# A change to a kernel

A Trainium2 kernel in raw Bass. Each change is traced through the code before it is run; then its result is given, and at the end why.

## The inputs

From the reference program:

~~~python
kernel_name = 'mk_xattn_ffn_d1_seqx_r4_ac5f2b'
~~~

The reference program's inputs, by name, type and shape:

~~~text
x: float32 [128, 128, 256]
ctx_1024: float32 [128, 128, 256]
L0_xattn_Wq: float32 [256, 256]
L0_xattn_bq: float32 [256]
L0_xattn_Wkv: float32 [256, 512]
L0_xattn_bkv: float32 [512]
L0_xattn_Wo: float32 [256, 256]
L0_xattn_bo: float32 [256]
L0_ffn_w_router: float32 [256]
L0_ffn_w_block: float32 [256, 256]
~~~

## The kernel

This version passes the check below.

~~~python
from contextlib import ExitStack
import concourse.bass as bass
from concourse import mybir
def cross_attention_routed_ffn(
    nc: bass.Bass,
    x: bass.AP,
    ctx_in: bass.AP,
    w_q: bass.AP,
    b_q: bass.AP,
    w_kv: bass.AP,
    b_kv: bass.AP,
    w_o: bass.AP,
    b_o: bass.AP,
    w_router: bass.AP,
    w_block: bass.AP,
    out: bass.AP,
):
    f32 = mybir.dt.float32
    f32r = mybir.dt.float32r
    ALU = mybir.AluOpType
    ACT = mybir.ActivationFunctionType
    AX = mybir.AxisListType
    B, T, E = x.shape
    H = 16
    D = E // H
    P = 128
    C = E // P
    J = 4
    KEEP = int(T * 0.75)
    DROP = T - KEEP
    EPS = 1e-5
    LOWEST = -3.4028234663852886e38
    SCALE = 1.0 / D ** 0.5
    assert T == P and E == C * P and B % 16 == 0 and DROP % 8 == 0
    BODY = 16
    GROUP = 8
    DVE_SUMS = 1
    ZW = E + 2
    ctx = ExitStack()
    with ctx:
        def sb(name, shape, dt=f32):
            return ctx.enter_context(nc.sbuf_tensor(name, shape, dt))
        def sem(name):
            return ctx.enter_context(nc.semaphore(name))
        x_sb = sb("x_sb", [P, 8, E])
        c_sb = sb("c_sb", [P, 8, E])
        xb_sb = sb("xb_sb", [P, 8, E])
        xhat = sb("xhat", [P, 2, E])
        t_hi = sb("t_hi", [P, 4, 2, C, 2 * T], f32r)
        t_lo = sb("t_lo", [P, 4, 2, C, 2 * T], f32r)
        q_raw = sb("q_raw", [P, C, 2, T])
        q_eo = sb("q_eo", [P, 2, C, 2, 2, T])
        k_sb = sb("k_sb", [P, 2, C, 2 * T])
        v_sb = sb("v_sb", [P, 2, E])
        v_pad = sb("v_pad", [P, 2, H // 2, 2, 2 * D])
        e_sb = sb("e_sb", [P, 2, J, C, 2, T])
        o_sb = sb("o_sb", [P, 2, E])
        x1_sb = sb("x1_sb", [P, 4, E])
        y_sb = sb("y_sb", [P, 16, E])
        yt_sb = sb("yt_sb", [P, 2, E])
        z_sb = sb("z_sb", [P, 16, ZW])
        s_sb = sb("s_sb", [P, 16, E])
        w_hi = {n: sb(f"w_{n}_hi", [P, C, E], f32r) for n in "qkv"}
        w_lo = {n: sb(f"w_{n}_lo", [P, C, E], f32r) for n in "qkv"}
        w_o_sb = sb("w_o_sb", [P, C, E])
        w_z_sb = sb("w_z_sb", [P, C, ZW])
        bq_sb = sb("bq_sb", [P, C])
        bk_sb = sb("bk_sb", [P, C])
        bv_sb = sb("bv_sb", [P, E])
        bo_sb = sb("bo_sb", [P, E])
        ident = sb("ident", [P, P])
        head_mask = sb("head_mask", [P, 2])
        eps_sb = sb("eps_sb", [P, 1])
        minus_half = sb("minus_half", [P, 1])
        st1 = sb("st1", [P, 2, 6])
        mv1 = sb("mv1", [P, 4, 2])
        ve1 = sb("ve1", [P, 4])
        rstd1 = sb("rstd1", [P, 4])
        st2 = sb("st2", [P, 2, 6])
        mv2 = sb("mv2", [P, 4, 2])
        ve2 = sb("ve2", [P, 4])
        rstd2 = sb("rstd2", [P, 4])
        neg_max = sb("neg_max", [P, 2, H])
        sums = sb("sums", [P, 2, H])
        recip = sb("recip", [P, 2, H])
        fence_sb = sb("fence_sb", [1, 3])
        cand = sb("cand", [GROUP, T])
        top8 = sb("top8", [GROUP, 8])
        keep_row = sb("keep_row", [GROUP, T])
        keep_col = sb("keep_col", [P, 2, GROUP])
        raw = z_sb[:, :, :].rearrange("p b e -> p (b e)")
        raw_w, at = {}, 0
        for n in "qkv":
            raw_w[n] = raw[:, at:at + C * E].rearrange("p (c e) -> p c e", c=C)
            at += C * E
        ps_s = ctx.enter_context(nc.psum_tensor("ps_s", [P, J, C, 2, T], f32))
        ps_a = ctx.enter_context(nc.psum_tensor("ps_a", [P, 512], f32))
        ps_y = ctx.enter_context(nc.psum_tensor("ps_y", [P, 512], f32))
        ps_attn, ps_proj = ps_a[:, 0:E], ps_a[:, E:2 * E]
        ps_vy = ps_y[:, 0:E]
        ps_cand, ps_keep = ps_y[0:GROUP, E:E + T], ps_y[:, E + T:E + T + GROUP]
        ps_t = ctx.enter_context(nc.psum_tensor("ps_t", [P, 512], f32))
        ps_q = ctx.enter_context(nc.psum_tensor("ps_q", [P, 512], f32))
        x_in = [sem(f"x_in{i}") for i in range(8)]
        c_in = [sem(f"c_in{i}") for i in range(8)]
        stored = [sem(f"stored{i}") for i in range(4)]
        w_in = {n: sem(f"w_{n}_in") for n in "qkvoz"}
        b_in = sem("b_in")
        const_ready = sem("const_ready")
        mask_step = sem("mask_step")
        v_pad_zero = sem("v_pad_zero")
        parity_ready = sem("parity_ready")
        head_mask_ready = sem("head_mask_ready")
        w_hi_ready = {n: sem(f"w_{n}_hi_ready") for n in "qkv"}
        w_lo_ready = {n: sem(f"w_{n}_lo_ready") for n in "qkv"}
        st1_ready, mv1_ready, ve1_ready, rstd1_ready = sem("st1_r"), sem("mv1_r"), sem("ve1_r"), sem("rstd1_r")
        st2_ready, mv2_ready, ve2_ready, rstd2_ready = sem("st2_r"), sem("mv2_r"), sem("ve2_r"), sem("rstd2_r")
        xhat_ready = sem("xhat_ready")
        xb_ready = sem("xb_ready")
        t_mm = sem("t_mm")
        t_hi_ready = sem("t_hi_ready")
        t_lo_ready = sem("t_lo_ready")
        q_mm = sem("q_mm")
        q_raw_ready = sem("q_raw_ready")
        q_eo_ready = sem("q_eo_ready")
        k_mm = sem("k_mm")
        k_ready = sem("k_ready")
        s_mm = [sem(f"s_mm{j}") for j in range(J)]
        max_ready = [sem(f"max_ready{j}") for j in range(J)]
        exp_ready = [sem(f"exp_ready{j}") for j in range(J)]
        sum_ready = sem("sum_ready")
        recip_ready = sem("recip_ready")
        v_mm = sem("v_mm")
        v_ready = sem("v_ready")
        v_pad_ready = sem("v_pad_ready")
        a_mm = sem("a_mm")
        o_ready = sem("o_ready")
        o_mm = sem("o_mm")
        x1_ready = sem("x1_ready")
        y_ready = sem("y_ready")
        y_mm = sem("y_mm")
        yt_ready = sem("yt_ready")
        z_mm = sem("z_mm")
        z_ready = sem("z_ready")
        s_ready = sem("s_ready")
        gelu_ready = sem("gelu_ready")
        d_ready = sem("d_ready")
        score_mm = sem("score_mm")
        cand_ready = sem("cand_ready")
        top_found = sem("top_found")
        top_dropped = sem("top_dropped")
        keep_row_ready = sem("keep_row_ready")
        keep_mm = sem("keep_mm")
        keep_col_ready = sem("keep_col_ready")
        final_ready = sem("final_ready")
        block = ctx.enter_context(nc.Block())
        class Slot:
            def __init__(self, eng, i, u, values):
                self.eng, self.i, self.u, self.values = eng, i, u, values
            def has(self, lag, count=1):
                if not isinstance(self.i, int):
                    return True
                b = BODY * self.i + self.u + lag
                return 0 <= b and b + count <= B
            def at(self, n):
                return isinstance(self.i, int) and BODY * self.i + self.u == n
            def after(self, n):
                return isinstance(self.i, int) and BODY * self.i + self.u > n
            def rows(self, dram, lag, count):
                b = self.u + lag
                view = dram.rearrange("(n b) t e -> n t b e", b=BODY)
                return view[self.i + b // BODY, :, b % BODY:b % BODY + count, :]
            def value(self, k):
                if isinstance(self.i, int):
                    assert BODY * self.i + k > 0
                    return min(BODY * self.i + k, B)
                assert BODY + k > 0
                if k not in self.values:
                    self.values[k] = self.eng.snap(self.i * BODY + k)
                return self.values[k]
            def upto(self, lag):
                return self.value(self.u + lag + 1)
            def dma(self, lag, per):
                return (self.u + lag) % 16 // per
            def landed(self, lag):
                return self.value((self.u + lag) // 16 * 16 + 16)
        def run(eng, slot, first, last):
            n = B // BODY
            for u in range(first, BODY):
                slot(Slot(eng, 0, u, {}))
            with eng.Fori(1, n - 1) as i:
                values = {}
                for u in range(BODY):
                    slot(Slot(eng, i, u, values))
            for u in range(last - (n - 1) * BODY):
                slot(Slot(eng, n - 1, u, {}))
        def group_at(s, phase, lag):
            return s.u % GROUP == phase and s.has(-lag, GROUP)
        WEIGHTS = (("q", -4), ("k", -3), ("v", -2))
        FIRST, LAST = -6, B + 10
        @block.sync
        def _(sp):
            def load(s):
                if s.u % 2 == 0 and s.has(10):
                    if s.has(3):
                        sp.wait_ge(xhat_ready, s.upto(3))
                    if s.has(3):
                        sp.wait_ge(xb_ready, s.upto(3))
                    if s.has(3):
                        sp.wait_ge(t_mm, s.upto(3))
                    r = (s.u + 10) % 8
                    n = ((s.u + 10) // 2) % 8
                    sp.dma_start(x_sb[:, r:r + 2, :], s.rows(x, 10, 2)).then_inc(x_in[n], 16)
                    sp.dma_start(c_sb[:, r:r + 2, :], s.rows(ctx_in, 10, 2)).then_inc(c_in[n], 16)
            for u in (-10, -8):
                load(Slot(sp, 0, u, {}))
            for n, src in (("q", w_q), ("k", w_kv[:, 0:E])):
                sp.dma_start(raw_w[n], src.rearrange("(c p) e -> p c e", p=P)).then_inc(w_in[n], 16)
            with nc.allow_non_contiguous_dma(reason="vectors of 256 elements, once"):
                sp.dma_start(bq_sb[:, :], b_q.rearrange("(c p) -> p c", p=P)).then_inc(b_in, 16)
                sp.dma_start(bk_sb[:, :], b_kv[0:E].rearrange("(c p) -> p c", p=P)).then_inc(b_in, 16)
            sp.dma_start(bv_sb[:, :], b_kv[E:2 * E].rearrange("(a e) -> a e", a=1).to_broadcast([P, E])).then_inc(b_in, 16)
            sp.dma_start(bo_sb[:, :], b_o.rearrange("(a e) -> a e", a=1).to_broadcast([P, E])).then_inc(b_in, 16)
            load(Slot(sp, 0, -6, {}))
            sp.dma_start(raw_w["v"], w_kv[:, E:2 * E].rearrange("(c p) e -> p c e", p=P)).then_inc(w_in["v"], 16)
            sp.dma_start(w_o_sb[:, :, :], w_o.rearrange("(c p) e -> p c e", p=P)).then_inc(w_in["o"], 16)
            sp.dma_start(w_z_sb[:, :, 0:E], w_block.rearrange("(c p) e -> p c e", p=P)).then_inc(w_in["z"], 16)
            with nc.allow_non_contiguous_dma(reason="a vector of 256 elements, once"):
                sp.dma_start(w_z_sb[:, :, E:E + 1], w_router.rearrange("(c p a) -> p c a", p=P, a=1)).then_inc(w_in["z"], 16)
            def slot(s):
                load(s)
                for phase, lag in ((0, 16), (2, 14)):
                    if s.u % GROUP == phase and s.has(-lag, 4):
                        sp.wait_ge(final_ready, s.upto(3 - lag))
                        r = (s.u - lag) % 16
                        sp.dma_start(s.rows(out, -lag, 4),
                                     s_sb[:, r:r + 4, :]).then_inc(stored[(r // 4) % 4], 16)
            run(sp, slot, -4, LAST + 3)
            for n in range(4):
                sp.wait_ge(stored[n], B)
        @block.tensor
        def _(pe):
            pe.wait_ge(const_ready, 1)
            def three_terms(dst, lhs, rhs):
                terms = [(a, b) for a, b in ((0, 0), (1, 0), (0, 1))]
                for c in range(C):
                    for n, (a, b) in enumerate(terms):
                        last = nc.tensor.matmul(dst, lhs(a, c), rhs(b, c), start=(c == 0 and n == 0),
                                                stop=(c == C - 1 and n == len(terms) - 1))
                return last
            def full_terms(dst, lhs, rhs):
                for c in range(C):
                    last = nc.tensor.matmul(dst, lhs(c), rhs(c), start=(c == 0), stop=(c == C - 1))
                return last
            def scores(s):
                if not s.has(0):
                    return
                r2, h = (s.u // 2) % 2, s.u % 2
                if h == 0:
                    pe.wait_ge(q_eo_ready, s.upto(1))
                    pe.wait_ge(k_ready, s.upto(1))
                if s.has(-1):
                    for j in range(J):
                        pe.wait_ge(exp_ready[j], s.upto(-1))
                for c in range(C):
                    for j in range(J):
                        rows = slice(32 * j, 32 * j + 32)
                        mm = nc.tensor.matmul(ps_s[:, j, c, :, :], k_sb[rows, r2, c, h * T:(h + 1) * T],
                                              q_eo[rows, r2, c, h, :, :], start=True, stop=True)
                        if c == C - 1:
                            mm.then_inc(s_mm[j], 1)
            def transpose_inputs(s):
                if not s.has(4):
                    return
                pe.wait_ge(xhat_ready, s.upto(4))
                if s.u % 2 == 0:
                    pe.wait_ge(c_in[s.dma(4, 2)], s.landed(4))
                if s.has(3):
                    pe.wait_ge(t_lo_ready, s.upto(3))
                if s.has(-4):
                    pe.wait_ge(z_ready, s.upto(-4))
                for kind in range(2):
                    for c in range(C):
                        src = (xhat[:, s.u % 2, c * P:(c + 1) * P] if kind == 0
                               else c_sb[:, (s.u + 4) % 8, c * P:(c + 1) * P])
                        n = kind * C + c
                        mm = nc.tensor.transpose(ps_t[:, n * T:(n + 1) * T], src, ident[:, :])
                mm.then_inc(t_mm, 1)
            def values(s):
                if not s.has(0):
                    return
                if s.has(-3):
                    pe.wait_ge(yt_ready, s.upto(-3))
                if group_at(s, 3, 11):
                    pe.wait_ge(cand_ready, s.upto(-4))
                if group_at(s, 6, 14):
                    pe.wait_ge(keep_col_ready, s.upto(-7))
                if s.at(0):
                    pe.wait_ge(w_lo_ready["v"], 1)
                pair, h = (s.u // 2) % 4, s.u % 2
                three_terms(ps_vy,
                            lambda a, c: (t_hi, t_lo)[a][:, pair, 1, c, h * T:(h + 1) * T],
                            lambda a, c: (w_hi, w_lo)[a]["v"][:, c, :]).then_inc(v_mm, 1)
            def block_product(s):
                if not s.has(-3):
                    return
                pe.wait_ge(yt_ready, s.upto(-3))
                pe.wait_ge(t_lo_ready, s.upto(4))
                if s.at(3):
                    pe.wait_ge(w_in["z"], 32)
                full_terms(ps_t[:, 0:ZW],
                           lambda c: yt_sb[:, (s.u - 3) % 2, c * T:(c + 1) * T],
                           lambda c: w_z_sb[:, c, :]).then_inc(z_mm, 1)
            def attention(s):
                if not s.has(-1):
                    return
                r = (s.u - 1) % 2
                pe.wait_ge(v_pad_ready, s.upto(-1))
                if s.has(-2):
                    pe.wait_ge(x1_ready, s.upto(-2))
                for c in range(C):
                    for par in range(2):
                        for j in range(J):
                            mm = nc.tensor.matmul(ps_attn[32 * j:32 * j + 32, c * T:(c + 1) * T],
                                                  v_pad[:, r, c * J + j, par, :], e_sb[:, r, j, c, par, :],
                                                  start=(par == 0), stop=(par == 1))
                mm.then_inc(a_mm, 1)
            def queries_or_keys(s):
                kind, lag = (0, 3) if s.u % 2 == 1 else (1, 2)
                if not s.has(lag):
                    return
                pair = ((s.u + lag) // 2) % 4
                if kind == 0:
                    pe.wait_ge(t_lo_ready, s.upto(4))
                    if s.has(2):
                        pe.wait_ge(k_ready, s.upto(2))
                else:
                    pe.wait_ge(q_raw_ready, s.upto(3))
                w = "qk"[kind]
                if s.at(-3) or s.at(-2):
                    pe.wait_ge(w_lo_ready[w], 1)
                for m in range(C):
                    mm = three_terms(ps_q[:, m * 2 * T:(m + 1) * 2 * T],
                                     lambda a, c: (w_hi, w_lo)[a][w][:, c, m * P:(m + 1) * P],
                                     lambda a, c: (t_hi, t_lo)[a][:, pair, kind, c, :])
                mm.then_inc((q_mm, k_mm)[kind], 2)
            def projection(s):
                if not s.has(-1):
                    return
                pe.wait_ge(o_ready, s.upto(-1))
                if s.at(1):
                    pe.wait_ge(w_in["o"], 16)
                full_terms(ps_proj,
                           lambda c: o_sb[:, (s.u - 1) % 2, c * T:(c + 1) * T],
                           lambda c: w_o_sb[:, c, :]).then_inc(o_mm, 1)
            def transpose_y(s):
                if not s.has(-2):
                    return
                pe.wait_ge(y_ready, s.upto(-2))
                pe.wait_ge(v_ready, s.upto(0))
                for c in range(C):
                    mm = nc.tensor.transpose(ps_vy[:, c * T:(c + 1) * T], y_sb[:, (s.u - 2) % 16, c * P:(c + 1) * P], ident[:, :])
                mm.then_inc(y_mm, 1)
            def router(s):
                if group_at(s, 2, 10):
                    pe.wait_ge(z_ready, s.upto(-3))
                    pe.wait_ge(v_ready, s.upto(0))
                    r = (s.u - 10) % 16
                    nc.tensor.transpose(ps_cand, z_sb[:, r:r + GROUP, E], ident[:, :]).then_inc(score_mm, 8)
                if group_at(s, 5, 13):
                    pe.wait_ge(keep_row_ready, s.upto(-6))
                    pe.wait_ge(v_ready, s.upto(0))
                    nc.tensor.transpose(ps_keep, keep_row[:, :], ident[0:GROUP, 0:GROUP]).then_inc(keep_mm, 8)
            def slot(s):
                scores(s)
                transpose_inputs(s)
                attention(s)
                values(s)
                block_product(s)
                queries_or_keys(s)
                projection(s)
                router(s)
                transpose_y(s)
            run(pe, slot, FIRST, LAST)
        @block.scalar
        def _(act):
            def weights_high(s):
                for n, first in WEIGHTS:
                    if s.at(first):
                        act.wait_ge(w_in[n], 16)
                        nc.scalar.copy(w_hi[n][:, :, :], raw_w[n]).then_inc(w_hi_ready[n], 1)
            def exps(s, j):
                if not s.has(0):
                    return
                r = s.u % 2
                act.wait_ge(max_ready[j], s.upto(0))
                if j == 0 and s.has(-2):
                    act.wait_ge(a_mm, s.upto(-2))
                    act.wait_ge(recip_ready, s.upto(-2))
                for c in range(C):
                    for par in range(2):
                        h = c * 2 * J + 2 * j + par
                        extra = {} if j == DVE_SUMS else {"accum_out": sums[:, r, h:h + 1]}
                        last = nc.scalar.activation(e_sb[:, r, j, c, par, :], ps_s[:, j, c, par, :], ACT.Exp,
                                                    bias=neg_max[:, r, h:h + 1], **extra)
                last.then_inc(exp_ready[j], 1)
            def y_copy(s):
                if s.has(-3):
                    act.wait_ge(y_mm, s.upto(-3))
                    if s.has(-5):
                        act.wait_ge(z_mm, s.upto(-5))
                    nc.scalar.copy(yt_sb[:, (s.u - 3) % 2, :], ps_vy).then_inc(yt_ready, 1)
            def inputs_high(s):
                if s.has(4):
                    act.wait_ge(t_mm, s.upto(4))
                    if s.has(-4):
                        act.wait_ge(v_mm, s.upto(-4))
                    pair, h = ((s.u + 4) // 2) % 4, s.u % 2
                    nc.scalar.copy(t_hi[:, pair, :, :, h * T:(h + 1) * T].rearrange("p k c t -> p (k c) t"),
                                   ps_t[:, :].rearrange("p (n t) -> p n t", t=T)).then_inc(t_hi_ready, 1)
            def keys(s):
                if s.u % 2 == 1 and s.has(1):
                    act.wait_ge(k_mm, s.upto(2))
                    if s.has(-2):
                        act.wait_ge(s_mm[J - 1], s.upto(-2))
                    if s.at(-1):
                        act.wait_ge(b_in, 64)
                    for c in range(C):
                        last = nc.scalar.activation(k_sb[:, ((s.u + 1) // 2) % 2, c, :], ps_q[:, c * 2 * T:(c + 1) * 2 * T],
                                                    ACT.Identity, bias=bk_sb[:, c:c + 1])
                    last.then_inc(k_ready, 2)
            def attention_copy(s):
                if s.has(-1):
                    act.wait_ge(a_mm, s.upto(-1))
                    if s.has(-3):
                        act.wait_ge(o_mm, s.upto(-3))
                    nc.scalar.copy(o_sb[:, (s.u - 1) % 2, :], ps_attn).then_inc(o_ready, 1)
            def product_copy(s):
                if s.has(-3):
                    act.wait_ge(z_mm, s.upto(-3))
                    if s.has(-16):
                        act.wait_ge(final_ready, s.upto(-16))
                    if s.at(3):
                        act.wait_ge(w_lo_ready["v"], 1)
                    nc.scalar.copy(z_sb[:, (s.u - 3) % 16, :], ps_t[:, 0:ZW]).then_inc(z_ready, 1)
            def gelu(s, first, count):
                act.wait_ge(z_ready, s.upto(first + count - 1))
                r = (s.u + first) % 16
                z = z_sb[:, r:r + count, 0:E]
                nc.scalar.activation(z, z, ACT.Gelu_apprx_tanh).then_inc(gelu_ready, count)
            def slot(s):
                weights_high(s)
                keys(s)
                y_copy(s)
                if s.at(B):
                    gelu(s, -GROUP, 5)
                inputs_high(s)
                exps(s, 0)
                if s.u % GROUP != 3:
                    attention_copy(s)
                    exps(s, 1)
                    exps(s, 2)
                    product_copy(s)
                    exps(s, 3)
                    if s.at(B) or s.at(B + 1) or s.at(B + 2):
                        gelu(s, -3, 1)
                else:
                    exps(s, 1)
                    attention_copy(s)
                    exps(s, 2)
                    exps(s, 3)
                    product_copy(s)
                    if s.has(-11, GROUP) and not s.at(B + 3):
                        gelu(s, -11, GROUP)
            run(act, slot, FIRST, LAST)
        @block.vector
        def _(dve):
            nc.vector.memset(v_pad[:, :, :, :, :], 0.0).then_inc(v_pad_zero, 1)
            dve.wait_ge(const_ready, 1)
            nc.vector.tensor_reduce(head_mask[:, :], ident[:, :].rearrange("p (g q d) -> p q g d", q=2, d=D), AX.XY,
                                    ALU.add).then_inc(parity_ready, 1)
            dve.wait_ge(parity_ready, 1)
            nc.vector.tensor_scalar(head_mask[:, :], head_mask[:, :], SCALE, None, ALU.mult).then_inc(head_mask_ready, 1)
            def weights_low(s):
                for n, first in WEIGHTS:
                    if s.at(first):
                        dve.wait_ge(w_hi_ready[n], 1)
                        nc.vector.tensor_tensor(w_lo[n][:, :, :], raw_w[n], w_hi[n][:, :, :].bitcast(f32),
                                                ALU.subtract).then_inc(w_lo_ready[n], 1)
            def maxima(s, j):
                if not s.has(0):
                    return
                dve.wait_ge(s_mm[j], s.upto(0))
                nc.vector.tensor_reduce(neg_max[:, s.u % 2, :].rearrange("p (c j q) -> p j c q", c=C, j=J)[:, j, :, :],
                                        ps_s[:, j, :, :, :], AX.X, ALU.max, negate=True).then_inc(max_ready[j], 1)
            def residual(s):
                if s.has(-2):
                    dve.wait_ge(o_mm, s.upto(-2))
                    dve.wait_ge(xb_ready, s.upto(-2))
                    if s.has(-6):
                        dve.wait_ge(s_ready, s.upto(-6))
                    nc.vector.tensor_tensor(x1_sb[:, (s.u - 2) % 4, :], ps_proj, xb_sb[:, (s.u - 2) % 8, :],
                                            ALU.add).then_inc(x1_ready, 1)
            def stats2(s):
                if s.has(-2):
                    dve.wait_ge(x1_ready, s.upto(-2))
                    nc.vector.bn_stats(st2[:, (s.u - 2) % 2, :], x1_sb[:, (s.u - 2) % 4, :]).then_inc(st2_ready, 1)
            def aggregate2(s):
                if s.has(-2):
                    dve.wait_ge(st2_ready, s.upto(-2))
                    fence(1)
                    nc.vector.bn_aggr(mv2[:, (s.u - 2) % 4, :], st2[:, (s.u - 2) % 2, :]).then_inc(mv2_ready, 1)
            def norm2(s):
                if s.has(-2):
                    r = (s.u - 2) % 4
                    dve.wait_ge(rstd2_ready, s.upto(-2))
                    if s.has(-16):
                        dve.wait_ge(d_ready, s.upto(-16))
                    if s.has(-16):
                        dve.wait_ge(s_ready, s.upto(-16))
                    nc.vector.tensor_scalar(y_sb[:, (s.u - 2) % 16, :], x1_sb[:, r, :], mv2[:, r, 0:1], rstd2[:, r:r + 1],
                                            ALU.subtract, ALU.mult).then_inc(y_ready, 1)
            def stats1(s):
                if s.has(6):
                    if s.u % 2 == 0:
                        dve.wait_ge(x_in[s.dma(6, 2)], s.landed(6))
                    nc.vector.bn_stats(st1[:, s.u % 2, :], x_sb[:, (s.u + 6) % 8, :]).then_inc(st1_ready, 1)
            def aggregate1(s):
                if s.has(6):
                    dve.wait_ge(st1_ready, s.upto(6))
                    fence(0)
                    nc.vector.bn_aggr(mv1[:, (s.u + 6) % 4, :], st1[:, s.u % 2, :]).then_inc(mv1_ready, 1)
            def norm1(s):
                if s.has(5):
                    r = (s.u + 5) % 4
                    dve.wait_ge(rstd1_ready, s.upto(5))
                    if s.has(3):
                        dve.wait_ge(t_mm, s.upto(3))
                    nc.vector.tensor_scalar(xhat[:, (s.u + 5) % 2, :], x_sb[:, (s.u + 5) % 8, :], mv1[:, r, 0:1],
                                            rstd1[:, r:r + 1], ALU.subtract, ALU.mult).then_inc(xhat_ready, 1)
            def inverse_sums(s):
                if s.has(-1):
                    dve.wait_ge(exp_ready[J - 1], s.upto(-1))
                    dve.wait_ge(sum_ready, s.upto(-1))
                    if s.has(-3):
                        dve.wait_ge(v_pad_ready, s.upto(-3))
                    nc.vector.reciprocal(recip[:, (s.u - 1) % 2, :], sums[:, (s.u - 1) % 2, :]).then_inc(recip_ready, 1)
            def dve_sums(s):
                if s.has(0):
                    dve.wait_ge(exp_ready[DVE_SUMS], s.upto(0))
                    nc.vector.tensor_reduce(
                        sums[:, s.u % 2, :].rearrange("p (c j q) -> p j c q", c=C, j=J)[:, DVE_SUMS, :, :],
                        e_sb[:, s.u % 2, DVE_SUMS, :, :, :], AX.X, ALU.add).then_inc(sum_ready, 1)
            def inputs_low(s):
                if s.has(4):
                    pair, h = ((s.u + 4) // 2) % 4, s.u % 2
                    dve.wait_ge(t_hi_ready, s.upto(4))
                    part = (slice(None), pair, slice(None), slice(None), slice(h * T, (h + 1) * T))
                    nc.vector.tensor_tensor(t_lo[part].rearrange("p k c t -> p (k c) t"),
                                            ps_t[:, :].rearrange("p (n t) -> p n t", t=T),
                                            t_hi[part].rearrange("p k c t -> p (k c) t").bitcast(f32),
                                            ALU.subtract).then_inc(t_lo_ready, 1)
            def queries(s):
                if s.u % 2 == 0 and s.has(2):
                    dve.wait_ge(q_mm, s.upto(3))
                    if s.has(1):
                        dve.wait_ge(q_eo_ready, s.upto(1))
                    if s.at(-2):
                        dve.wait_ge(b_in, 64)
                    nc.vector.tensor_tensor(q_raw[:, :, :, :].rearrange("p c b t -> p c (b t)"),
                                            ps_q[:, :].rearrange("p (c t) -> p c t", c=C),
                                            bq_sb[:, :].rearrange("p (c a) -> p c a", a=1).to_broadcast([P, C, 2 * T]),
                                            ALU.add).then_inc(q_raw_ready, 2)
            def values(s):
                if s.has(0):
                    dve.wait_ge(v_mm, s.upto(0))
                    if s.has(-2):
                        dve.wait_ge(v_pad_ready, s.upto(-2))
                    nc.vector.tensor_tensor(v_sb[:, s.u % 2, :], ps_vy, bv_sb[:, :], ALU.add).then_inc(v_ready, 1)
            def fence(n):
                nc.vector.memset(fence_sb[:, n:n + 1], 0.0)
            def router(s, step):
                phase = (3, 3, 3, 3, 4, 4, 4, 4, 5, 5, 6)[step]
                lag = phase + GROUP
                if not group_at(s, phase, lag):
                    return
                if step == 0:
                    dve.wait_ge(score_mm, s.upto(7 - lag))
                    dve.wait_ge(yt_ready, s.upto(-3))
                    nc.vector.tensor_scalar(cand[:, :], ps_cand[:, ::-1], -1.0, None, ALU.mult).then_inc(cand_ready, 8)
                elif step <= 8:
                    rnd, replace = divmod(step - 1, 2)
                    if replace:
                        dve.wait_ge(top_found, s.upto(2 * rnd + 1 - lag))
                        fence(2)
                        nc.vector.match_replace(cand[:, :], top8[:, :], cand[:, :], LOWEST).then_inc(top_dropped, 2)
                    else:
                        if rnd == 0:
                            dve.wait_ge(cand_ready, s.upto(7 - lag))
                        else:
                            dve.wait_ge(top_dropped, s.upto(2 * rnd - 1 - lag))
                        fence(2)
                        nc.vector.max(top8[:, :], cand[:, :]).then_inc(top_found, 2)
                elif step == 9:
                    dve.wait_ge(top_dropped, s.upto(7 - lag))
                    if s.has(-1 - lag):
                        dve.wait_ge(keep_mm, s.upto(-1 - lag))
                    nc.vector.tensor_scalar(keep_row[:, ::-1], cand[:, :], LOWEST, None, ALU.is_gt).then_inc(keep_row_ready, 8)
                elif step == 10:
                    dve.wait_ge(keep_mm, s.upto(7 - lag))
                    if s.has(-3):
                        dve.wait_ge(yt_ready, s.upto(-3))
                    nc.vector.tensor_copy(keep_col[:, ((s.u - lag) // 8) % 2, :], ps_keep).then_inc(keep_col_ready, 8)
            def final(s):
                for phase, lag in ((6, 14), (7, 13), (0, 12), (1, 11)):
                    if s.u % GROUP == phase and s.has(-lag, 2):
                        dve.wait_ge(d_ready, s.upto(1 - lag))
                        if phase == 6:
                            dve.wait_ge(keep_col_ready, s.upto(7 - lag))
                        for b in range(2):
                            k = s.u - lag + b
                            nc.vector.scalar_tensor_tensor(s_sb[:, k % 16, :], z_sb[:, k % 16, 0:E],
                                                           keep_col[:, (k // 8) % 2, k % 8:k % 8 + 1], s_sb[:, k % 16, :],
                                                           ALU.mult, ALU.add).then_inc(final_ready, 1)
            def slot(s):
                stats1(s)
                if not s.at(-4):
                    weights_low(s)
                queries(s)
                router(s, 4)
                inverse_sums(s)
                maxima(s, 0)
                residual(s)
                norm1(s)
                maxima(s, 1)
                router(s, 5)
                aggregate1(s)
                stats2(s)
                maxima(s, 2)
                router(s, 6)
                router(s, 8)
                router(s, 0)
                router(s, 10)
                router(s, 1)
                aggregate2(s)
                inputs_low(s)
                maxima(s, 3)
                if s.at(-4):
                    weights_low(s)
                router(s, 2)
                values(s)
                router(s, 9)
                norm2(s)
                router(s, 3)
                final(s)
                dve_sums(s)
                router(s, 7)
            run(dve, slot, FIRST, LAST)
        @block.gpsimd
        def _(pool):
            nc.gpsimd.memset(ident[:, :], 0.0).then_inc(mask_step, 1)
            nc.gpsimd.memset(eps_sb[:, :], EPS).then_inc(mask_step, 1)
            nc.gpsimd.memset(minus_half[:, :], -0.5).then_inc(mask_step, 1)
            nc.gpsimd.memset(w_z_sb[:, :, E + 1:E + 2], 0.0).then_inc(mask_step, 1)
            pool.wait_ge(mask_step, 4)
            nc.gpsimd.affine_select(out=ident[:, :], in_=ident[:, :], compare_op=ALU.not_equal, fill=1.0, base=0,
                                    pattern=[[-1, P]], channel_multiplier=1).then_inc(const_ready, 1)
            pool.wait_ge(head_mask_ready, 1)
            pool.wait_ge(v_pad_zero, 1)
            def rstd(s, lag, mv, ve, dst, mv_ready, ve_ready, ready):
                r = (s.u + lag) % 4
                pool.wait_ge(mv_ready, s.upto(lag))
                nc.gpsimd.tensor_tensor(ve[:, r:r + 1], mv[:, r, 1:2], eps_sb[:, :], ALU.add).then_inc(ve_ready, 1)
                pool.wait_ge(ve_ready, s.upto(lag))
                nc.gpsimd.tensor_tensor(dst[:, r:r + 1], ve[:, r:r + 1], minus_half[:, :], ALU.pow).then_inc(ready, 1)
            def values_over_sums(s):
                if s.has(-1):
                    r = (s.u - 1) % 2
                    pool.wait_ge(recip_ready, s.upto(-1))
                    pool.wait_ge(v_ready, s.upto(-1))
                    if s.has(-3):
                        pool.wait_ge(a_mm, s.upto(-3))
                    for par in range(2):
                        src = v_sb[:, r, :].rearrange("p (g q d) -> p g q d", q=2, d=D)[:, :, par, :]
                        rec = recip[:, r, :].rearrange("p (g q a) -> p g q a", q=2, a=1)[:, :, par, :]
                        last = nc.gpsimd.tensor_tensor(v_pad[:, r, :, par, par * D:(par + 1) * D], src,
                                                       rec.to_broadcast([P, H // 2, D]), ALU.mult)
                    last.then_inc(v_pad_ready, 1)
            def residual_sum(s):
                if s.has(-3):
                    pool.wait_ge(y_ready, s.upto(-3))
                    if (s.u - 3) % 4 == 0 and s.has(-19):
                        pool.wait_ge(stored[s.dma(-19, 4)], s.landed(-19))
                    nc.gpsimd.tensor_tensor(s_sb[:, (s.u - 3) % 16, :], x1_sb[:, (s.u - 3) % 4, :], y_sb[:, (s.u - 3) % 16, :],
                                            ALU.add).then_inc(s_ready, 1)
            def queries_even_odd(s):
                if s.u % 2 == 0 and s.has(2):
                    pool.wait_ge(q_raw_ready, s.upto(3))
                    if s.has(-1):
                        pool.wait_ge(s_mm[J - 1], s.upto(-1))
                    for par in range(2):
                        last = nc.gpsimd.tensor_tensor(q_eo[:, ((s.u + 2) // 2) % 2, :, :, par, :], q_raw[:, :, :, :],
                                                       head_mask[:, par:par + 1].rearrange("p (a b c) -> p a b c", a=1, b=1).to_broadcast([P, C, 2, T]),
                                                       ALU.mult)
                    last.then_inc(q_eo_ready, 2)
            def input_and_bias(s):
                if s.has(3):
                    if s.u % 2 == 1:
                        pool.wait_ge(x_in[s.dma(3, 2)], s.landed(3))
                    if s.has(-5):
                        pool.wait_ge(x1_ready, s.upto(-5))
                    if s.at(-3):
                        pool.wait_ge(b_in, 64)
                    nc.gpsimd.tensor_tensor(xb_sb[:, (s.u + 3) % 8, :], x_sb[:, (s.u + 3) % 8, :], bo_sb[:, :],
                                            ALU.add).then_inc(xb_ready, 1)
            def gelu_minus_y(s, first, count, known):
                if not s.has(first, count):
                    return
                pool.wait_ge(gelu_ready, s.upto(known))
                for b in range(count):
                    k = (s.u + first + b) % 16
                    nc.gpsimd.tensor_tensor(z_sb[:, k, 0:E], z_sb[:, k, 0:E], y_sb[:, k, :], ALU.subtract).then_inc(d_ready, 1)
            def slot(s):
                residual_sum(s)
                values_over_sums(s)
                input_and_bias(s)
                queries_even_odd(s)
                if s.has(-2):
                    rstd(s, -2, mv2, ve2, rstd2, mv2_ready, ve2_ready, rstd2_ready)
                phase = s.u % GROUP
                if phase >= 4 and not s.after(B):
                    gelu_minus_y(s, phase - 16, 2, -phase - 1)
                for n in range(3):
                    if s.at(B + 1 + n):
                        gelu_minus_y(s, 2 * n - 9, (3, 3, 2)[n], 2 * n - 9 + (3, 3, 2)[n] - 1)
                if s.has(6):
                    rstd(s, 6, mv1, ve1, rstd1, mv1_ready, ve1_ready, rstd1_ready)
            run(pool, slot, FIRST, LAST)
_INS = ["x", "ctx_1024", "L0_xattn_Wq", "L0_xattn_bq", "L0_xattn_Wkv", "L0_xattn_bkv", "L0_xattn_Wo", "L0_xattn_bo",
        "L0_ffn_w_router", "L0_ffn_w_block"]
def kernel(**inputs):
    import numpy as _np
    import concourse.bacc as _bacc
    from concourse import mybir as _mybir
    from concourse.bass_utils import run_bass_kernel_spmd as _run
    nc = _bacc.Bacc("TRN2", target_bir_lowering=False, num_devices=1)
    arrays, args = {}, []
    for name in _INS:
        a = _np.ascontiguousarray(inputs[name])
        arrays[f"in_{name}"] = a
        args.append(nc.dram_tensor(f"in_{name}", a.shape, _mybir.dt.from_np(a.dtype), kind="ExternalInput").ap())
    shape = inputs["x"].shape
    args.append(nc.dram_tensor("out", shape, _mybir.dt.float32, kind="ExternalOutput").ap())
    cross_attention_routed_ffn(nc, *args)
    r = _run(nc, [arrays], core_ids=[0])
    return r.results[0]["out"]
~~~

## The check

Each version is built for the chip and then run in the instruction-level simulator with its race detector on. The run must end, and the outputs must be finite and agree with the reference within bounds. A version can fail by a data race, a semaphore race, a deadlock, NaN or inf, wrong values, a read of memory that it has not written, or a refusal by the build. The simulator fills memory that was never written with NaN and refuses most reads of bytes that still belong to an earlier tile. The race detector takes semaphore waits and drains, with what follows from them, as order. Queue order serves between TensorE's matmuls and transposes, except in the row-tile case below; on another engine it does not order a compute instruction's write after an earlier compute instruction's read, whatever the distance. It also counts as data races, when nothing orders them, two engines on one PSUM bank and 32-partition quadrant, reads included; two matmuls from different row tiles of one tiling mode into one bank and quadrant; and two Pool instructions in which different Q7 cores both read or both write the same 16 partitions, the cores being counted from each operand's start partition. A wait on an engine's compute instruction covers its earlier compute instructions. Most reads of SBUF or PSUM bytes last written under another tensor's name are refused, padding included.

## Change 1, to the kernel above

~~~diff
--- before.py
+++ after.py
@@ -51,8 +51,7 @@
         q_raw = sb("q_raw", [P, C, 2, T])
         q_eo = sb("q_eo", [P, 2, C, 2, 2, T])
         k_sb = sb("k_sb", [P, 2, C, 2 * T])
-        v_sb = sb("v_sb", [P, 2, E])
-        v_pad = sb("v_pad", [P, 2, H // 2, 2, 2 * D])
+        v_pad = sb("v_pad", [P, 2, H // 2, 3, D])
         e_sb = sb("e_sb", [P, 2, J, C, 2, T])
         o_sb = sb("o_sb", [P, 2, E])
         x1_sb = sb("x1_sb", [P, 4, E])
@@ -66,7 +65,11 @@
         w_z_sb = sb("w_z_sb", [P, C, ZW])
         bq_sb = sb("bq_sb", [P, C])
         bk_sb = sb("bk_sb", [P, C])
-        bv_sb = sb("bv_sb", [P, E])
+        bv_raw = sb("bv_raw", [2, E])
+        bv_hi = sb("bv_hi", [2, E], f32r)
+        bv_hl = sb("bv_hl", [2, E], f32r)
+        ones_raw = sb("ones_raw", [2, T])
+        ones_r = sb("ones_r", [2, T], f32r)
         bo_sb = sb("bo_sb", [P, E])
         ident = sb("ident", [P, P])
         head_mask = sb("head_mask", [P, 2])
@@ -131,7 +134,7 @@
         sum_ready = sem("sum_ready")
         recip_ready = sem("recip_ready")
         v_mm = sem("v_mm")
-        v_ready = sem("v_ready")
+        bv_in, bv_hi_ready, bv_lo_ready, bv_ready = sem("bv_in"), sem("bv_hi_ready"), sem("bv_lo_ready"), sem("bv_ready")
         v_pad_ready = sem("v_pad_ready")
         a_mm = sem("a_mm")
         o_ready = sem("o_ready")
@@ -219,7 +222,7 @@
             with nc.allow_non_contiguous_dma(reason="vectors of 256 elements, once"):
                 sp.dma_start(bq_sb[:, :], b_q.rearrange("(c p) -> p c", p=P)).then_inc(b_in, 16)
                 sp.dma_start(bk_sb[:, :], b_kv[0:E].rearrange("(c p) -> p c", p=P)).then_inc(b_in, 16)
-            sp.dma_start(bv_sb[:, :], b_kv[E:2 * E].rearrange("(a e) -> a e", a=1).to_broadcast([P, E])).then_inc(b_in, 16)
+            sp.dma_start(bv_raw[:, :], b_kv[E:2 * E].rearrange("(a e) -> a e", a=1).to_broadcast([2, E])).then_inc(bv_in, 16)
             sp.dma_start(bo_sb[:, :], b_o.rearrange("(a e) -> a e", a=1).to_broadcast([P, E])).then_inc(b_in, 16)
             load(Slot(sp, 0, -6, {}))
             sp.dma_start(raw_w["v"], w_kv[:, E:2 * E].rearrange("(c p) e -> p c e", p=P)).then_inc(w_in["v"], 16)
@@ -241,12 +244,12 @@
         @block.tensor
         def _(pe):
             pe.wait_ge(const_ready, 1)
-            def three_terms(dst, lhs, rhs):
+            def three_terms(dst, lhs, rhs, last_too=True):
                 terms = [(a, b) for a, b in ((0, 0), (1, 0), (0, 1))]
                 for c in range(C):
                     for n, (a, b) in enumerate(terms):
                         last = nc.tensor.matmul(dst, lhs(a, c), rhs(b, c), start=(c == 0 and n == 0),
-                                                stop=(c == C - 1 and n == len(terms) - 1))
+                                                stop=(last_too and c == C - 1 and n == len(terms) - 1))
                 return last
             def full_terms(dst, lhs, rhs):
                 for c in range(C):
@@ -287,7 +290,7 @@
                         mm = nc.tensor.transpose(ps_t[:, n * T:(n + 1) * T], src, ident[:, :])
                 mm.then_inc(t_mm, 1)
             def values(s):
-                if not s.has(0):
+                if not s.has(-1):
                     return
                 if s.has(-3):
                     pe.wait_ge(yt_ready, s.upto(-3))
@@ -295,12 +298,16 @@
                     pe.wait_ge(cand_ready, s.upto(-4))
                 if group_at(s, 6, 14):
                     pe.wait_ge(keep_col_ready, s.upto(-7))
-                if s.at(0):
+                if s.at(1):
                     pe.wait_ge(w_lo_ready["v"], 1)
-                pair, h = (s.u // 2) % 4, s.u % 2
+                    pe.wait_ge(bv_ready, 1)
+                if s.has(-2):
+                    pe.wait_ge(v_pad_ready, s.upto(-2))
+                pair, h = ((s.u - 1) // 2) % 4, (s.u - 1) % 2
                 three_terms(ps_vy,
                             lambda a, c: (t_hi, t_lo)[a][:, pair, 1, c, h * T:(h + 1) * T],
-                            lambda a, c: (w_hi, w_lo)[a]["v"][:, c, :]).then_inc(v_mm, 1)
+                            lambda a, c: (w_hi, w_lo)[a]["v"][:, c, :], last_too=False)
+                nc.tensor.matmul(ps_vy, ones_r[:, :], bv_hl[:, :], start=False, stop=True).then_inc(v_mm, 1)
             def block_product(s):
                 if not s.has(-3):
                     return
@@ -322,7 +329,7 @@
                     for par in range(2):
                         for j in range(J):
                             mm = nc.tensor.matmul(ps_attn[32 * j:32 * j + 32, c * T:(c + 1) * T],
-                                                  v_pad[:, r, c * J + j, par, :], e_sb[:, r, j, c, par, :],
+                                                  v_pad[:, r, c * J + j, par:par + 2, :].rearrange("p a d -> p (a d)"), e_sb[:, r, j, c, par, :],
                                                   start=(par == 0), stop=(par == 1))
                 mm.then_inc(a_mm, 1)
             def queries_or_keys(s):
@@ -357,25 +364,25 @@
                 if not s.has(-2):
                     return
                 pe.wait_ge(y_ready, s.upto(-2))
-                pe.wait_ge(v_ready, s.upto(0))
+                pe.wait_ge(v_pad_ready, s.upto(-1))
                 for c in range(C):
                     mm = nc.tensor.transpose(ps_vy[:, c * T:(c + 1) * T], y_sb[:, (s.u - 2) % 16, c * P:(c + 1) * P], ident[:, :])
                 mm.then_inc(y_mm, 1)
             def router(s):
                 if group_at(s, 2, 10):
                     pe.wait_ge(z_ready, s.upto(-3))
-                    pe.wait_ge(v_ready, s.upto(0))
+                    pe.wait_ge(v_pad_ready, s.upto(-1))
                     r = (s.u - 10) % 16
                     nc.tensor.transpose(ps_cand, z_sb[:, r:r + GROUP, E], ident[:, :]).then_inc(score_mm, 8)
                 if group_at(s, 5, 13):
                     pe.wait_ge(keep_row_ready, s.upto(-6))
-                    pe.wait_ge(v_ready, s.upto(0))
+                    pe.wait_ge(v_pad_ready, s.upto(-1))
                     nc.tensor.transpose(ps_keep, keep_row[:, :], ident[0:GROUP, 0:GROUP]).then_inc(keep_mm, 8)
             def slot(s):
                 scores(s)
+                values(s)
                 transpose_inputs(s)
                 attention(s)
-                values(s)
                 block_product(s)
                 queries_or_keys(s)
                 projection(s)
@@ -389,6 +396,14 @@
                     if s.at(first):
                         act.wait_ge(w_in[n], 16)
                         nc.scalar.copy(w_hi[n][:, :, :], raw_w[n]).then_inc(w_hi_ready[n], 1)
+                if s.at(-1):
+                    act.wait_ge(bv_in, 16)
+                    act.wait_ge(const_ready, 1)
+                    nc.scalar.copy(ones_r[:, :], ones_raw[:, :])
+                    nc.scalar.copy(bv_hi[:, :], bv_raw[:, :]).then_inc(bv_hi_ready, 1)
+                if s.at(0):
+                    act.wait_ge(bv_lo_ready, 1)
+                    nc.scalar.copy(bv_hl[0:1, :], bv_hi[0:1, :].bitcast(f32)).then_inc(bv_ready, 1)
             def exps(s, j):
                 if not s.has(0):
                     return
@@ -424,7 +439,7 @@
                     if s.has(-2):
                         act.wait_ge(s_mm[J - 1], s.upto(-2))
                     if s.at(-1):
-                        act.wait_ge(b_in, 64)
+                        act.wait_ge(b_in, 48)
                     for c in range(C):
                         last = nc.scalar.activation(k_sb[:, ((s.u + 1) // 2) % 2, c, :], ps_q[:, c * 2 * T:(c + 1) * 2 * T],
                                                     ACT.Identity, bias=bk_sb[:, c:c + 1])
@@ -487,6 +502,10 @@
                         dve.wait_ge(w_hi_ready[n], 1)
                         nc.vector.tensor_tensor(w_lo[n][:, :, :], raw_w[n], w_hi[n][:, :, :].bitcast(f32),
                                                 ALU.subtract).then_inc(w_lo_ready[n], 1)
+                if s.at(-1):
+                    dve.wait_ge(bv_hi_ready, 1)
+                    nc.vector.tensor_tensor(bv_hl[:, :], bv_raw[:, :], bv_hi[:, :].bitcast(f32),
+                                            ALU.subtract).then_inc(bv_lo_ready, 1)
             def maxima(s, j):
                 if not s.has(0):
                     return
@@ -542,8 +561,6 @@
                 if s.has(-1):
                     dve.wait_ge(exp_ready[J - 1], s.upto(-1))
                     dve.wait_ge(sum_ready, s.upto(-1))
-                    if s.has(-3):
-                        dve.wait_ge(v_pad_ready, s.upto(-3))
                     nc.vector.reciprocal(recip[:, (s.u - 1) % 2, :], sums[:, (s.u - 1) % 2, :]).then_inc(recip_ready, 1)
             def dve_sums(s):
                 if s.has(0):
@@ -566,17 +583,23 @@
                     if s.has(1):
                         dve.wait_ge(q_eo_ready, s.upto(1))
                     if s.at(-2):
-                        dve.wait_ge(b_in, 64)
+                        dve.wait_ge(b_in, 48)
                     nc.vector.tensor_tensor(q_raw[:, :, :, :].rearrange("p c b t -> p c (b t)"),
                                             ps_q[:, :].rearrange("p (c t) -> p c t", c=C),
                                             bq_sb[:, :].rearrange("p (c a) -> p c a", a=1).to_broadcast([P, C, 2 * T]),
                                             ALU.add).then_inc(q_raw_ready, 2)
-            def values(s):
-                if s.has(0):
-                    dve.wait_ge(v_mm, s.upto(0))
-                    if s.has(-2):
-                        dve.wait_ge(v_pad_ready, s.upto(-2))
-                    nc.vector.tensor_tensor(v_sb[:, s.u % 2, :], ps_vy, bv_sb[:, :], ALU.add).then_inc(v_ready, 1)
+            def values_over_sums(s):
+                if s.has(-1):
+                    r = (s.u - 1) % 2
+                    dve.wait_ge(v_mm, s.upto(-1))
+                    dve.wait_ge(recip_ready, s.upto(-1))
+                    if s.has(-3):
+                        dve.wait_ge(a_mm, s.upto(-3))
+                    nc.vector.tensor_tensor(v_pad[:, r, :, 0:3:2, :],
+                                            ps_vy.rearrange("p (g q d) -> p g q d", q=2, d=D),
+                                            recip[:, r, :].rearrange("p (g q a) -> p g q a", q=2, a=1)
+                                            .to_broadcast([P, H // 2, 2, D]),
+                                            ALU.mult).then_inc(v_pad_ready, 1)
             def fence(n):
                 nc.vector.memset(fence_sb[:, n:n + 1], 0.0)
             def router(s, step):
@@ -630,6 +653,7 @@
                 router(s, 4)
                 inverse_sums(s)
                 maxima(s, 0)
+                values_over_sums(s)
                 residual(s)
                 norm1(s)
                 maxima(s, 1)
@@ -648,7 +672,6 @@
                 if s.at(-4):
                     weights_low(s)
                 router(s, 2)
-                values(s)
                 router(s, 9)
                 norm2(s)
                 router(s, 3)
@@ -662,7 +685,8 @@
             nc.gpsimd.memset(eps_sb[:, :], EPS).then_inc(mask_step, 1)
             nc.gpsimd.memset(minus_half[:, :], -0.5).then_inc(mask_step, 1)
             nc.gpsimd.memset(w_z_sb[:, :, E + 1:E + 2], 0.0).then_inc(mask_step, 1)
-            pool.wait_ge(mask_step, 4)
+            nc.gpsimd.memset(ones_raw[:, :], 1.0).then_inc(mask_step, 1)
+            pool.wait_ge(mask_step, 5)
             nc.gpsimd.affine_select(out=ident[:, :], in_=ident[:, :], compare_op=ALU.not_equal, fill=1.0, base=0,
                                     pattern=[[-1, P]], channel_multiplier=1).then_inc(const_ready, 1)
             pool.wait_ge(head_mask_ready, 1)
@@ -673,19 +697,6 @@
                 nc.gpsimd.tensor_tensor(ve[:, r:r + 1], mv[:, r, 1:2], eps_sb[:, :], ALU.add).then_inc(ve_ready, 1)
                 pool.wait_ge(ve_ready, s.upto(lag))
                 nc.gpsimd.tensor_tensor(dst[:, r:r + 1], ve[:, r:r + 1], minus_half[:, :], ALU.pow).then_inc(ready, 1)
-            def values_over_sums(s):
-                if s.has(-1):
-                    r = (s.u - 1) % 2
-                    pool.wait_ge(recip_ready, s.upto(-1))
-                    pool.wait_ge(v_ready, s.upto(-1))
-                    if s.has(-3):
-                        pool.wait_ge(a_mm, s.upto(-3))
-                    for par in range(2):
-                        src = v_sb[:, r, :].rearrange("p (g q d) -> p g q d", q=2, d=D)[:, :, par, :]
-                        rec = recip[:, r, :].rearrange("p (g q a) -> p g q a", q=2, a=1)[:, :, par, :]
-                        last = nc.gpsimd.tensor_tensor(v_pad[:, r, :, par, par * D:(par + 1) * D], src,
-                                                       rec.to_broadcast([P, H // 2, D]), ALU.mult)
-                    last.then_inc(v_pad_ready, 1)
             def residual_sum(s):
                 if s.has(-3):
                     pool.wait_ge(y_ready, s.upto(-3))
@@ -710,7 +721,7 @@
                     if s.has(-5):
                         pool.wait_ge(x1_ready, s.upto(-5))
                     if s.at(-3):
-                        pool.wait_ge(b_in, 64)
+                        pool.wait_ge(b_in, 48)
                     nc.gpsimd.tensor_tensor(xb_sb[:, (s.u + 3) % 8, :], x_sb[:, (s.u + 3) % 8, :], bo_sb[:, :],
                                             ALU.add).then_inc(xb_ready, 1)
             def gelu_minus_y(s, first, count, known):
@@ -722,7 +733,6 @@
                     nc.gpsimd.tensor_tensor(z_sb[:, k, 0:E], z_sb[:, k, 0:E], y_sb[:, k, :], ALU.subtract).then_inc(d_ready, 1)
             def slot(s):
                 residual_sum(s)
-                values_over_sums(s)
                 input_and_bias(s)
                 queries_even_odd(s)
                 if s.has(-2):
~~~

### Trace

1. Hunks in order, with T=128, E=256, C=2, H=16, D=16, J=4.
 - Buffers: `v_sb` goes; `v_pad` becomes [P,2,8,3,16].
 - `bv_sb` becomes `bv_raw`, `bv_hi`, `bv_hl`, `ones_raw`, `ones_r` on 2 partitions.
 - Semaphores: `v_ready` goes; `bv_in`, `bv_hi_ready`, `bv_lo_ready`, `bv_ready` arrive.
 - sync: the V bias lands as 2 rows on `bv_in`.
 - tensor: `three_terms` can leave `stop` unset; `values` treats b=u-1, adds a K=2 bias matmul and a `v_pad_ready` wait; `attention` reads `par:par+2`.
 - tensor: `transpose_y` and `router` wait on `v_pad_ready`; `values` moves to second place in the slot.
 - scalar: bias and ones copies at slots -1 and 0; `b_in` 48.
 - vector: bias low part at slot -1; the `v_pad_ready` wait leaves `inverse_sums`; `values` gives way to `values_over_sums`, placed after `maxima(s, 0)`.
 - gpsimd: a fifth memset and `mask_step` 5; `values_over_sums` goes; `b_in` 48.

2. Is the `v_pad` layout right? The write `v_pad[:, r, :, 0:3:2, :]` puts even heads in third 0 and odd heads in third 2. The read with par=0 gives (even, zeros) and with par=1 gives (zeros, odd). Thirds par and par+1 are adjacent, so `p (a d)` has 32 contiguous columns, matching the 32-row output. The middle third is filled by the opening memset. That memset and the later writes are both on vector, and `dve.wait_ge(parity_ready, 1)` waits on a later vector instruction, so it covers the memset. The layout holds.

3. Are the bias operands written before they are read? `bv_raw` is filled by the DMA and read after `act.wait_ge(bv_in, 16)`; the vector subtract follows `bv_hi_ready`, so it follows the DMA too. `ones_raw` is set before `const_ready`, through `mask_step` 5. The subtract writes low parts into both rows of `bv_hl`; scalar then overwrites row 0 with the high part after `bv_lo_ready`. Row 0 plus row 1 times ones gives the bias. `bv_ready` comes from scalar after the `ones_r` copy, so the wait in `if s.at(1):` covers both operands. `bv_hi` is reread by scalar at slot 0 after `bv_lo_ready`, which follows `bv_hi_ready`.
 All operands start at partition 0, and the SBUF growth is small. The remaining `b_in` increments are bq, bk and bo, 3×16 = 48, matching the new waits.

4. Is the vector product legal? One tensor input is in PSUM and one in SBUF, which the Trainium skill's PSUM page permits (at most one PSUM tensor input). The output has three free dimensions, 8×2×16, and both inputs match it.

5. Does the removed wait leave `recip` open? `inverse_sums` in slot u writes the half that `values_over_sums` read for b=u-3 in slot u-2, on the same engine, so queue order does not serve. The retained `dve.wait_ge(sum_ready, s.upto(-1))` waits for `dve_sums` of slot u-1, a vector instruction issued after that read. It covers the read, so the removal is safe. `v_pad` reuse keeps `a_mm` at `s.upto(-3)`.

6. Is the bank `ps_y` shared in order? PE `values` in slot u waits for `yt_ready` up to b=u-3 and `v_pad_ready` up to b=u-2, so both earlier readers of `ps_vy` are done. `transpose_y` and `router` wait for `v_pad_ready` up to b=u-1. The group readers on vector, which read `ps_cand` and `ps_keep`, are guarded by the `cand_ready` and `keep_col_ready` waits inside `values`. Those two waits were left unchanged, and the engine order around them has moved, so they need a trip by hand.

7. First trips. Slot 1: PE `scores` for b=1, then `values` for b=0 brings `v_mm` to 1. Vector slot 1: `maxima(s, 0)` uses the new scores, then `values_over_sums` waits `v_mm` ≥ 1+(-1)+1 = 1. It passes. So in every slot vector waits, at its seventh call, for PE `values` of the same slot. Slots 2 to 10 have no group wait in `values`: phase 3 at slot 3 has u-11 = -8 and phase 6 at slot 6 has u-14 = -8, so `has` is false. PE slot 10 issues the score transpose after `v_pad_ready`, `score_mm` = 8.

8. Slot 11 on PE. 11 % 8 = 3 and `s.has(-11, 8)` is 0..8, true. `values` meets `pe.wait_ge(cand_ready, s.upto(-4))`, a wait for 11-4+1 = 8, before any matmul of b=10. `v_mm` stands at 10, from b=0..9 in slots 1 to 10.

9. Which instruction brings `cand_ready` to 8? Only `router(s, 0)` on vector: `.then_inc(cand_ready, 8)`, with phase 3, lag 11, so its first trip is also slot 11. Its place is after `maxima(s, 2)`, `router(s, 6)` and `router(s, 8)`. Earlier in that slot stands `values_over_sums(s)`, whose `dve.wait_ge(v_mm, s.upto(-1))` needs 11-1+1 = 11. The eleventh increment is the bias matmul of PE slot 11, behind the `cand_ready` wait.

10. Can anything break this cycle? Could an earlier `cand_ready` increment meet it? No group precedes b=0..7, so the semaphore is 0. Could vector reach step 0 by another path? The stream is in order and each wait blocks what follows. Before the change, step 0 stood ahead of the vector `values(s)` in the slot and nothing before it needed that slot's `v_mm`. Now PE waits for vector and vector for PE. These slots are unrolled by `run` from -6 to 15, so the wait values are plain constants and slot 11 is always reached.

11. Remaining places. The same shape recurs at phase 6: PE slot 14 waits for `keep_col_ready` at 14-7+1 = 8, produced by `router(s, 10)` in vector slot 14, behind `values_over_sums`. Other new waits close: `attention` waits for `x1_ready` in slot u, whose `residual` now sits behind `values_over_sums`, and PE `values` was moved ahead of `attention`. `yt_ready` comes from scalar's early `y_copy`, which needs only slot u-1 of PE. `t_hi` reuse waits `v_mm` up to b=u-4, done in PE slot u-3.

12. Weighing: layout, bias, semaphore totals and reuse close, and no race appears in slots before 11. The circular wait at slot 11 between `cand_ready` ≥ 8 on PE and `v_mm` ≥ 11 on vector is certain on every schedule. The forecast is a deadlock.

Verdict before the run: it deadlocks (chance of passing: 2 in 100).

### Result

The version deadlocked.

~~~text
DeadlockException: Deadlock detected!
simulate(): machine quiescent with 11 timeline(s) still parked — deadlock:
  Core 0: PE waits for DVE, DVE waits for PE.
  The program has branches, so an instruction said to be still to come may never run.
  Core 0: PE is stuck at I-1105 (EventSemaphore, just before kernel.py:251): cand_ready (Sem188) is 0 and must be >= 8. DVE I-6133 (TensorScalarPtr, kernel.py:613) would add 8, but comes 12 instructions after I-6113, where DVE is stuck; 5 more instructions would add to it.
  Core 0: DVE is stuck at I-6113 (EventSemaphore, just before kernel.py:598): v_mm (Sem169) is 10 and must be >= 11. PE I-1112 (Matmult, kernel.py:310) would add 1, but comes 7 instructions after I-1105, where PE is stuck; 37 more instructions would add to it.
  Core 0: ACT is stuck at I-4220 (EventSemaphore, just before kernel.py:434): t_mm (Sem147) is 15 and must be >= 16. PE I-1119 (Matmult, kernel.py:290) would add 1, but comes 12 instructions after I-1105, where PE is stuck; 32 more instructions would add to it.
  Core 0: SP 
~~~

## Trying a fix

Steps 8 and 9 found this fault: PE at I-1105 needs `cand_ready` 8, DVE at I-6113 needs `v_mm` 11. A repair must put `router(s, 0)` ahead of `values_over_sums(s)`. Step 11's `keep_col_ready` twin needs the same for `router(s, 10)`. The PE waits guard bank `ps_y` and stay.

~~~diff
--- before.py
+++ after.py
@@ -654,4 +654,6 @@
                 inverse_sums(s)
                 maxima(s, 0)
+                router(s, 0)
+                router(s, 10)
                 values_over_sums(s)
                 residual(s)
@@ -664,6 +666,4 @@
                 router(s, 6)
                 router(s, 8)
-                router(s, 0)
-                router(s, 10)
                 router(s, 1)
                 aggregate2(s)
~~~

Both moved reads need only the transposes of PE's previous slot and scalar's `y_copy`, which itself needs only PE's previous slot, so `values` on PE can proceed in slots 11 and 14. The `yt_ready` waits still keep the reads apart from PE and scalar on bank `ps_y`. `cand` and `keep_col` are reused many slots later. The main risk is a race first reached after slot 11, in the loop or the tail; tracing those found none. Chance of passing: 90 in 100.

The patched version passed the check.

The pass confirms that moving both calls removes the deadlock and brings no race or wrong value in the simulator; the patched version was not run on a chip. The patch cures the fault and keeps all of the change. The `score_mm`, `keep_mm` and `yt_ready` waits now stand ahead of `residual(s)` and `norm1(s)` on vector. The move of `router(s, 10)` was not tested alone.

## Why change 1 failed

The rule comes from the code and the message: each engine runs its own stream in order, and two waits that each need an increment standing behind the other never end.

In the kernel before the change the `router(s, 0)` and `router(s, 10)` calls preceded the vector `values(s)`, and nothing before them needed that slot's `v_mm`. A chip would hang too: the Trainium skill's debugging page lists unsatisfiable semaphore waits as a cause of hangs. No chip run is shown.

The trace in hindsight. The forecast was right, and steps 8 to 10 decided it. Step 11's second cycle, at slot 14, was not reached in the failing version, since slot 11 stops it first; the patched version does not have it, because `router(s, 10)` now precedes `values_over_sums`. The patched version settles the doubts closed in steps 2, 3, 5 and 6 for the simulator only: the `v_pad` layout, the bias rows, the 48 in `b_in`, the dropped wait in `inverse_sums` and the order on `ps_y`.

To carry over. When a consumer is moved earlier in an engine's per-slot order and now waits on another engine's same-slot result, list the waits that stand before that result on the other engine. Check that none needs an increment placed after the moved consumer, including those that fire only in some slots.
